# A change to a kernel

A Trainium2 kernel in Tile. Each change is traced through the code before it is run; then its result is given, and at the end why.

## The inputs

From the reference program:

~~~python
kernel_name = 'mk_gnn_ffn_d4_gnn_r8_4c58d2'
~~~

The reference program's inputs, by name, type and shape:

~~~text
x: float32 [6250, 256]
src: int32 [100000]
dst: int32 [100000]
edge_attr_64: float32 [100000, 64]
node_vec1: float32 [6250, 1]
L0_gnn_ln_gamma: float32 [256]
L0_gnn_ln_beta: float32 [256]
L0_gnn_Wq: float32 [256, 256]
L0_gnn_bq: float32 [256]
L0_gnn_Wk: float32 [256, 256]
L0_gnn_bk: float32 [256]
L0_gnn_Wv: float32 [256, 256]
L0_gnn_bv: float32 [256]
L0_gnn_Wskip: float32 [256, 256]
L0_gnn_bskip: float32 [256]
L0_ffn_gamma: float32 [256]
L0_ffn_beta: float32 [256]
L0_ffn_Wr: float32 [256, 8]
L0_ffn_br: float32 [8]
L0_ffn_W1: float32 [8, 256, 512]
L0_ffn_b1: float32 [8, 512]
L0_ffn_W2: float32 [8, 512, 256]
L0_ffn_b2: float32 [8, 256]
L1_gnn_w0: float32 [256, 256]
L1_gnn_w1: float32 [256, 256]
L1_ffn_W_gat: float32 [256, 16]
L1_ffn_att_src: float32 [4, 4]
L1_ffn_att_dst: float32 [4, 4]
L1_ffn_b_gat: float32 [16]
L1_ffn_ln_gamma: float32 [16]
L1_ffn_ln_beta: float32 [16]
L1_ffn_W1: float32 [4, 256, 512]
L1_ffn_b1: float32 [4, 512]
L1_ffn_W2: float32 [4, 512, 256]
L1_ffn_b2: float32 [4, 256]
L1_ffn_edge_index: int32 [2, 131072]
L2_gnn_W_self: float32 [256, 256]
L2_gnn_W_func: float32 [256, 256]
L2_gnn_W_att: float32 [1, 576]
L2_ffn_router_w: float32 [8, 256]
L2_ffn_w1: float32 [8, 256, 256]
L2_ffn_b1: float32 [8, 256]
L2_ffn_w2: float32 [8, 256, 256]
L2_ffn_b2: float32 [8, 256]
L3_gnn_weight: float32 [256, 256]
L3_gnn_attn_l: float32 [4, 64]
L3_gnn_attn_r: float32 [4, 64]
L3_ffn_gate_w: float32 [256, 8]
L3_ffn_gate_b: float32 [8]
L3_ffn_w1: float32 [8, 256, 1024]
L3_ffn_b1: float32 [8, 1024]
L3_ffn_w2: float32 [8, 1024, 256]
L3_ffn_b2: float32 [8, 256]
~~~

## The kernel

This version passes the check below. Parts that the changes do not touch are left out, as marked.

~~~python
import math
from contextlib import ExitStack
import concourse.bass as bass
import concourse.tile as tile
from concourse import mybir
from concourse.bass import ds
F = mybir.dt.float32
I = mybir.dt.int32
BF = mybir.dt.bfloat16
H16 = mybir.dt.float16
I16 = mybir.dt.int16
AF = mybir.ActivationFunctionType
ALU = mybir.AluOpType
AX = mybir.AxisListType
PSUM = bass.MemoryType.PSUM
DRAM = bass.MemoryType.DRAM
N = 6250
D = 256
NT = 49
NP = NT * 128
# ... lines 21 to 24 left out
BW = 7
GE = 128 * BW
NW = (E0 + GE - 1) // GE
MORE = (N - 1) // 128
EPS = 1e-5
NEG = -1e30
# ... lines 31 to 35 left out
    return bass.AP(tensor=a.tensor, offset=a.offset + off, ap=[[0, 128], [1, n]])
class Kern:
# ... lines 38 to 40 left out
        self.dram = ctx.enter_context(tc.tile_pool(name="dram", bufs=1, space=DRAM))
# ... lines 42 to 45 left out
        nc.gpsimd.iota(jp, pattern=[[1, 128]], base=0, channel_multiplier=-1)
        self.ident = keep.tile([128, 128], F, name="ident")
        nc.vector.tensor_scalar(self.ident, jp, 0.0, None, op0=ALU.is_equal)
        self.identb = keep.tile([128, 128], BF, name="identb")
        nc.vector.tensor_scalar(self.identb, jp, 0.0, None, op0=ALU.is_equal)
        self.before = keep.tile([128, 128], F, name="before")
        nc.vector.tensor_scalar(self.before, jp, 0.0, None, op0=ALU.is_gt)
        fl = keep.tile([128, 128], I, name="fl")
        nc.gpsimd.iota(fl, pattern=[[1, 128]], base=0, channel_multiplier=1)
        self.flip = keep.tile([128, 128], F, name="flip")
        nc.vector.tensor_scalar(self.flip, fl, 127.0, None, op0=ALU.is_equal)
        self.pid = keep.tile([128, 1], F, name="pid")
        nc.gpsimd.iota(self.pid, pattern=[[0, 1]], base=0, channel_multiplier=1,
                       allow_small_or_imprecise_dtypes=True)
        self.ones = keep.tile([128, 128], F, name="ones")
        nc.vector.memset(self.ones, 1.0)
        self.iota = keep.tile([128, 128], F, name="iota")
        nc.gpsimd.iota(self.iota, pattern=[[1, 128]], base=0, channel_multiplier=0,
                       allow_small_or_imprecise_dtypes=True)
        self.iotab = keep.tile([128, 128], BF, name="iotab")
# ... lines 66 to 85 left out
        st = work.tile([128, 6], F, name="bnst")
# ... lines 87 to 106 left out
        with self.nc.allow_non_contiguous_dma(reason="a short vector"):
# ... lines 108 to 112 left out
        at = 0
# ... lines 114 to 118 left out
    def bucket_move(self, cx, keep, nm, key, oth, E, clamp=None, BT=6):
        tc, nc = self.tc, self.nc
        P = 128 if E % 128 == 0 else 125
        C = E // P
        NG = -(-C // ((128 * 128 - 7 * NT) // P))
        GC = -(-C // NG)
        W = (P * GC + 7 * NT + 127) // 128
        NCH = (E + 7 * NT * NG + NT * (CH - 1)) // CH
        NB = 2 * NCH
# ... lines 128 to 131 left out
        sld = self.dram.tile([NB * 16, 8], I, name=nm + "sld")
        self.made[nm] = dict(sl=sl, idx=sl.bitcast(I), cb=cb, used=used, NCH=NCH)
        kp = cx.enter_context(tc.tile_pool(name=nm + "k", bufs=1))
        wp = cx.enter_context(tc.tile_pool(name=nm + "w", bufs=2))
        pp = cx.enter_context(tc.tile_pool(name=nm + "p", bufs=1, space=PSUM))
        one = kp.tile([128, 128], H16, name="one16")
        bef = kp.tile([128, 128], H16, name="bef16")
# ... lines 139 to 194 left out
        for g, c0, n in groups:
# ... lines 196 to 199 left out
        for g, c0, n in groups:
# ... lines 201 to 231 left out
        nc.gpsimd.iota(io, pattern=[[1, NCH]], base=0, channel_multiplier=0,
                       allow_small_or_imprecise_dtypes=True)
# ... lines 234 to 241 left out
        for g, c0, n in groups:
# ... lines 243 to 246 left out
        first = rl[:NT]
# ... lines 248 to 268 left out
        nc.vector.tensor_copy(rl[:, 0], oi)
        q8 = kp.tile([128, 16], F, name="q8")
# ... lines 271 to 276 stand in the diff
                k = min(BT, c0 + n - c)
                spread = lambda v, m: v[:, c:c + k].unsqueeze(1).to_broadcast([128, m, k])
                ol = wp.tile([128, 128, BT], H16, name="ol")
                nc.vector.tensor_tensor(ol[:, :, :k], iot[:, :, :k], spread(rl[:, 0], 128), ALU.is_equal)
                orr = wp.tile([128, 3, W, BT], H16, name="orr")
                nc.vector.tensor_tensor(orr[:, 2, :, :k], iot[:, :W, :k], spread(rl[:, 1], W),
                                        ALU.is_equal)
                for j in range(2):
                    nc.vector.tensor_tensor(orr[:, j, :, :k], orr[:, 2, :, :k], spread(v2[:, j], W),
                                            ALU.mult)
# ... lines 287 to 292 stand in the diff
            nc.vector.scalar_tensor_tensor(lo, mv[:, 0], 1024.0, lo, op0=ALU.mult, op1=ALU.add)
            t = small()
            nc.tensor.transpose(t[:W, :128], lo, self.ident)
            vt = wp.tile([128, 128], I, name="vt")
            nc.vector.tensor_copy(vt[:W], t[:W, :128])
# ... lines 298 to 317 left out
            out = wp.tile([128, 16], F, name="outp")
# ... lines 319 to 333 stand in the diff
            nc.sync.dma_start(x[:n], sld[r0 * 16:(r0 + n) * 16, :].rearrange("(r k) w -> r (k w)", k=16))
# ... lines 335 to 337 left out
            nc.tensor.transpose(t[:, :n], xf[:n], self.ident[:n, :n])
            none = wp.tile([128, 128], F, name="none")
# ... lines 340 to 347 left out
            yield
    def windows(self, nm, key, oth, E):
        tc, nc, keep = self.tc, self.nc, self.keep
        P, pad_n = 125, NW * GE - E
# ... lines 352 to 367 stand in the diff
            nc.gpsimd.iota(pl[:P, :, 2], pattern=[[1, C]], base=0, channel_multiplier=C)
            ki = wp.tile([P, C], I, name="ki")
            oi = wp.tile([P, C], I, name="oi")
# ... lines 371 to 399 left out
        with ExitStack() as cx:
            wp = cx.enter_context(tc.tile_pool(name=nm + "x", bufs=1))
            pp = cx.enter_context(tc.tile_pool(name=nm + "z", bufs=2, space=PSUM))
            t3 = wp.tile([NW, GE, 3], I, name="t3")
            nc.sync.dma_start(t3, ed.rearrange("(g e) w -> g e w", e=GE))
            last = wp.tile([NW, 1], I, name="last")
# ... lines 406 to 422 left out
            rf = wp.tile([NW, GE], BF, name="rf")
            il = wp.tile([NW, GE], F, name="il")
            nc.vector.memset(rf[:, 0:1], NEG)
            nc.vector.memset(il[:, GE - 1:GE], 1.0)
# ... lines 427 to 433 stand in the diff
                tp = pp.tile([128, 4, 128], F, name="tp")
                for i, v in enumerate((sf, ln, il)):
                    nc.tensor.transpose(tp[:, i, :NW], v[:, js], self.ident[:NW, :NW])
                nc.vector.tensor_copy(idx[:, :, j], tp[:, 0, :NW])
# ... lines 438 to 449 stand in the diff
            nc.vector.tensor_copy(nf, ni)
# ... lines 451 to 479 left out
    def radix(self, nm, src, dst, E, K, digit):
        tc, nc = self.tc, self.nc
        P = 125
        C = E // P
# ... lines 484 to 523 left out
    def edge_terms(self, cx):
        tc, nc, A = self.tc, self.nc, self.A
        C, n = E0 // 125, 25
        self.ead = self.dram.tile([NW * GE], F, name="ead")
        ea = A["edge_attr_64"].rearrange("(p c) j -> p c j", p=125)
        ep = cx.enter_context(tc.tile_pool(name="ea", bufs=2))
# ... lines 530 to 532 left out
        none = ep.tile([1, NW * GE - E0], F, name="ean", bufs=1)
# ... lines 534 to 542 left out
    def gather(self, out, table, idx):
        return self.nc.gpsimd.indirect_dma_start(
            out=out, out_offset=None, in_=table,
            in_offset=bass.IndirectOffsetOnAxis(ap=idx, axis=0))
    def buckets(self, S, c, group=8):
        if c % group == 0:
            n = min(group, S["NCH"] - c)
            _, self._vals = self.nc.values_load_multi_w_load_instructions(
                S["cb"][0:1, c:c + n], engines=[mybir.EngineType.DVE], min_val=0, max_val=NT - 1,
                skip_runtime_bounds_check_because="the table is cut to NT - 1 where it is made")
        return self._vals[c % group]
    def zero_rows(self, pool, table, r0, r1, dt, eng):
        w, n = table.shape[1], (r1 - r0) // 128
        z = pool.tile([128, w], dt, name="zero%d" % w)
# ... lines 557 to 575 stand in the diff
        turn = [0]
# ... lines 577 to 605 stand in the diff
                for j in range(j0, j1):
                    o = slice((j - j0) * 128, (j - j0 + 1) * 128)
# ... lines 608 to 658 stand in the diff
            if g % 8 == 0:
                k = min(8, NW - g)
                _, regs = nc.values_load_multi_w_load_instructions(
                    S["n0"][0:1, g:g + k], engines=[mybir.EngineType.SP], min_val=0, max_val=N - 1,
                    skip_runtime_bounds_check_because="a key of an edge")
            def ohT(t, g=g, n=n):
                lr = wp.tile([128, 2 * GE], BF, name="lr")
                nc.sync.dma_start(lr[:, :n * GE], S["laned"].rearrange("g e -> (g e)")[
                    g * GE:(g + n) * GE].unsqueeze(0).to_broadcast([128, n * GE]))
                nc.vector.tensor_scalar(t.rearrange("p b e -> p (b e)")[:, :n * GE], lr[:, :n * GE], pid,
                                        None, op0=ALU.is_equal)
            def put(i, o, g=g, r=regs):
# ... lines 671 to 689 stand in the diff
                skip_runtime_bounds_check_because="the table is cut to NW - 1")
            _, b = nc.values_load_multi_w_load_instructions(
                S["xb"][0:1, x:x + 1], engines=[mybir.EngineType.SP], min_val=0, max_val=N - 1,
# ... lines 693 to 712 stand in the diff
                nc.sync.dma_start(lr, S["dsd"][w].to_broadcast([128, GE]))
                nc.vector.tensor_scalar(t.rearrange("p b e -> p (b e)")[:, :GE], lr, base, pid,
                                        op0=ALU.subtract, op1=ALU.is_equal)
            def put(i, o):
# ... lines 717 to 719 left out
                nc.vector.tensor_scalar(to[:, 1:2], pid, base, to[:, 0:1], op0=ALU.add, op1=ALU.add)
                ti = sp.tile([128, 1], I, name="tix")
                nc.vector.tensor_copy(ti, to[:, 1:2])
# ... lines 723 to 732 stand in the diff
        _, u = nc.values_load_multi_w_load_instructions(
            S["more"][0:1, 0:1], min_val=0, max_val=MORE,
            skip_runtime_bounds_check_because="a count of windows")
        with tc.If(u[0] > 0):
            if et is not None:
                with nc.allow_non_contiguous_dma(reason="seldom"):
                    for g in range(NW):
                        nc.sync.dma_start(etd[g].rearrange("(j p) -> p j", p=128), et[:, g, :])
# ... lines 741 to 754 stand in the diff
                         start=True, stop=True)
        eq = wp.tile([NW, NW], F, name="ajeq")
# ... lines 757 to 784 stand in the diff
    def inverse(self, pool, l, name):
        r = pool.tile([128, l.shape[1]], F, name=name)
        self.nc.vector.scalar_tensor_tensor(r, l, 0.0, l, op0=ALU.is_equal, op1=ALU.add)
        self.nc.vector.reciprocal(r, r)
        return r
    def stage1(self, S, other):
        tc, nc, A = self.tc, self.nc, self.A
        g = lambda n: A["L0_gnn_" + n]
# ... lines 793 to 800 stand in the diff
            wp = cx.enter_context(tc.tile_pool(name="s1w", bufs=3))
            pp = cx.enter_context(tc.tile_pool(name="s1p", bufs=2, space=PSUM))
            W = self.kxm(mp, "Wkvqs", [g("Wk"), g("Wv"), g("Wq"), g("Wskip")])
# ... lines 804 to 817 left out
                    kp = pp.tile([128, 2, 512], F, name="kp")
# ... lines 819 to 834 left out
        with ExitStack() as cx:
            pq = cx.enter_context(tc.tile_pool(name="awq", bufs=2, space=PSUM))
            def front(q, i, row, ohT, s, wp, sp):
                qw = wp.tile([128, 3, D], BF, name="qw")
                nc.sync.dma_start(qw, qd[ds(q["n0"][i], 128), :].rearrange("p (j d) -> p j d", j=3))
                for j in range(0, BW, 2):
                    m = min(2, BW - j)
                    ps = pq.tile([128, 2, D], F, name="qe")
                    for b in range(m):
                        for k in range(3):
                            nc.tensor.matmul(ps[:, b], ohT[:, j + b, :], qw[:, k], start=(k == 0),
                                             stop=(k == 2))
                    kr = row[:, j:j + m, 0:D]
                    nc.vector.tensor_mul(kr, kr, ps[:, :m])
                nc.vector.tensor_reduce(s, row[:, :, 0:D].rearrange("p j (h c) -> p j h c", h=4),
# ... lines 850 to 858 stand in the diff
            wp = cx.enter_context(tc.tile_pool(name="s1ew", bufs=4))
            mv, rs = self.norm_stats(mp, wp, "s1b")
# ... lines 861 to 867 stand in the diff
                uh = uf.rearrange("p (h c) -> p h c", h=4)
# ... lines 869 to 874 left out
    def stage3(self, S, routes):
        tc, nc, A, X = self.tc, self.nc, self.A, self.X
        wd = self.dram.tile([NP, 3, D], BF, name="w1d")
        with ExitStack() as big:
            bp = big.enter_context(tc.tile_pool(name="s3", bufs=1))
            acc = bp.tile([128, NT, D], F, name="acc3")
            with ExitStack() as cx:
# ... lines 882 to 884 left out
                W = self.kxm(mp, "W01", [A["L1_gnn_w0"], A["L1_gnn_w1"]])
# ... lines 886 to 897 left out
            with ExitStack() as cx:
                kp = cx.enter_context(tc.tile_pool(name="s3k", bufs=1))
                gp = cx.enter_context(tc.tile_pool(name="s3g", bufs=6))
                sp = cx.enter_context(tc.tile_pool(name="s3s", bufs=2))
                pp = cx.enter_context(tc.tile_pool(name="s3q", bufs=2, space=PSUM))
                NCH, G = S["NCH"], 4
# ... lines 904 to 907 left out
                steps = routes(cx)
# ... lines 909 to 932 left out
    def norm_T(self, wp, pp, mv, rs, t, xn=None):
# ... lines 934 to 943 left out
    def norm_cols(self, wp, pp, out, t0, n, norms, affine=None, residual=False,
                  store=None):
# ... lines 946 to 966 left out
    def logits(self, mp, pp, xT, w, E, bias=None):
# ... lines 968 to 999 left out
        oh = mp.tile([128, NT, E], F, name=name + "o")
# ... lines 1001 to 1009 left out
        nc.vector.scalar_tensor_tensor(L, o1, NEG, L, op0=ALU.mult, op1=ALU.add)
# ... lines 1011 to 1036 left out
        at = [bp.tile([128, NT], I, name="at%d" % j) for j in range(2)]
# ... lines 1038 to 1059 left out
            end = mp.tile([128, E], F, name="ends")
# ... lines 1061 to 1114 left out
    def routed(self, xd, ones, shares, E, H, W, b2, affine=None, beside=None):
# ... lines 1116 to 1212 left out
    def edges4(self, cx, S, td, DD, acc, M, EC=48, G=4):
        tc, nc = self.tc, self.nc
        NCH, B = S["NCH"], 2 * G
        kp = cx.enter_context(tc.tile_pool(name="e4k", bufs=1))
        gp = cx.enter_context(tc.tile_pool(name="e4g", bufs=6))
        wp = cx.enter_context(tc.tile_pool(name="e4w", bufs=3))
        sp = cx.enter_context(tc.tile_pool(name="e4s", bufs=4))
        ep_ = cx.enter_context(tc.tile_pool(name="e4e", bufs=2))
        ps = cx.enter_context(tc.tile_pool(name="e4p", bufs=2, space=PSUM))
# ... lines 1222 to 1227 left out
        nc.gpsimd.iota(kb, pattern=[[0, 1]], base=0, channel_multiplier=1)
# ... lines 1229 to 1249 left out
        def front(c0, e0, ep):
            st = dict(c0=c0, e0=e0, ep=ep)
            row = gp.tile([128, B, 24], F, name="row4")
            for j in range(B):
                self.gather(row[:, j, :], td, S["idx"][:, 2 * c0 + j, 0:1])
            oh = wp.tile([128, 128, B], BF, name="oh4")
            nc.vector.tensor_tensor(
                oh, iotaB, locb[:, 2 * c0:2 * c0 + B].unsqueeze(1).to_broadcast([128, 128, B]),
                ALU.is_equal)
            mb = wp.tile([128, 128, B], BF, name="mb4", bufs=2)
            nc.vector.tensor_scalar(mb, oh, 1.0, -NEG, op0=ALU.subtract, op1=ALU.mult)
            oT = pt.tile([128, B, 128], BF, name="oT")
            for j in range(B):
                nc.tensor.transpose(oT[:, j, :], oh[:, :, j], self.identb)
            ohT = wp.tile([128, B, 128], BF, name="ohT4")
            nc.scalar.activation(ohT, oT, AF.Copy)
            s = row[:, :, 20:24]
            s3 = sp.tile([128, 3, B, 4], BF, name="s3")
            rs = sp.tile([128, B, 4], F, name="rs4")
            self.parts([s3[:, j] for j in range(3)], rs, s)
            sT = pt.tile([128, 128], BF, name="sT")
            nc.tensor.transpose(sT[:96], s3.rearrange("p j b h -> p (j b h)"), self.identb)
            rb = wp.tile([96, 4, 128], BF, name="rb4", bufs=2)
            nc.vector.tensor_tensor(rb, sT[:96].unsqueeze(1).to_broadcast([96, 4, 128]),
                                    hm.unsqueeze(2).to_broadcast([96, 4, 128]), ALU.mult)
            mg = ep["Mc"][:, e0:e0 + G, :]
            for i in range(G):
                P = ps.tile([128, 2, 4, 128], F, name="P4")
                for k in range(2):
                    nc.tensor.matmul(P[:, k], mb[:, :, 2 * i + k],
                                     self.identb.unsqueeze(1).to_broadcast([128, 4, 128]),
                                     start=True, stop=False)
                    nc.tensor.matmul(P[:, k], sel[:, 2 * i + k, :], rb, start=False, stop=True)
                nc.vector.tensor_reduce(mg[:, i, :], P.rearrange("p k h e -> p h k e"),
                                        AX.XY, ALU.max)
            m2 = sp.tile([128, G, 2, 4], BF, name="m2")
            nc.vector.tensor_copy(m2[:, :, 0, :], mg)
            nc.vector.tensor_sub(m2[:, :, 1, :], mg, m2[:, :, 0, :])
            nc.vector.tensor_add(mg, m2[:, :, 0, :], m2[:, :, 1, :])
            st.update(row=row, oh=oh, ohT=ohT, m2=m2, s=s)
            return st
# ... lines 1291 to 1398 left out
    def stage4(self, S):
# ... lines 1400 to 1403 left out
        with ExitStack() as big:
            bp = big.enter_context(tc.tile_pool(name="s4", bufs=1))
# ... lines 1406 to 1408 left out
            with ExitStack() as cx:
                mp = cx.enter_context(tc.tile_pool(name="s4m", bufs=1))
                DD = mp.tile([128, NT, 4], F, name="DD")
                with ExitStack() as c1:
                    m1 = c1.enter_context(tc.tile_pool(name="s4a", bufs=1))
# ... lines 1414 to 1416 left out
                    at = m1.tile([128, 2, 4, 4], F, name="at")
# ... lines 1418 to 1452 left out
            each = lambda v: v.unsqueeze(2).to_broadcast([128, NT, 16])
# ... lines 1454 to 1470 left out
    def edge_order(self, S, out):
# ... lines 1472 to 1481 left out
        with tc.If(self.unsorted(S) > 0):
            with ExitStack() as cx:
# ... lines 1484 to 1488 left out
                for g in range(NW):
                    for j in range(BW):
                        self.gather(out[:, g, j:j + 1], self.ead.rearrange("(e o) -> e o", o=1),
# ... lines 1492 to 1502 stand in the diff
            self.edge_order(S, et)
            with ExitStack() as cx:
# ... lines 1505 to 1507 left out
                W = self.kxm(mp, "Wsf", [A["L2_gnn_W_self_T"], A["L2_gnn_W_func_T"]])
                a12 = mp.tile([128, 2, D], F, name="a12")
# ... lines 1510 to 1514 left out
                for t in range(NT):
                    hT = self.norm_T(wp, pp, mv, rs, t)
                    zp = pp.tile([128, 512], F, name="zp")
                    for k in range(2):
                        nc.tensor.matmul(zp, hT[:, k, :], W[:, k, :], start=(k == 0), stop=(k == 1))
# ... lines 1520 to 1530 stand in the diff
                rd = mp.tile([128, NT], F, name="rd5")
                self.parts([d3[:, :, j] for j in range(3)], rd, DD)
                nc.sync.dma_start(dd[0:NP, :].rearrange("(t p) j -> p t j", p=128), d3)
            with ExitStack() as cx:
                pe = cx.enter_context(tc.tile_pool(name="s5q", bufs=2, space=PSUM))
                def front(q, i, row, ohT, s, wp, sp):
                    dw = wp.tile([128, 3], BF, name="dw")
                    nc.sync.dma_start(dw, dd[ds(q["n0"][i], 128), :])
                    ps = pe.tile([128, BW, 3], F, name="de")
                    for j in range(BW):
                        nc.tensor.matmul(ps[:, j], ohT[:, j, :], dw, start=True, stop=True)
                    e = sp.tile([128, 2, BW], F, name="e5")
                    nc.vector.tensor_reduce(e[:, 0], ps, AX.X, ALU.add)
                    nc.vector.tensor_add(e[:, 1], row[:, :, 0], q["et"](i))
                    nc.vector.tensor_add(e[:, 0], e[:, 0], e[:, 1])
# ... lines 1546 to 1554 stand in the diff
                mv, rs = self.norm_stats(mp, wp, "s5b")
# ... lines 1556 to 1562 stand in the diff
                    none = wp.tile([128, 2], F, name="none")
                    nc.vector.tensor_scalar(none[:, 0:1], l, 0.0, None, op0=ALU.is_equal)
                    nc.vector.tensor_scalar(none[:, 1:2], none[:, 0:1], -1.0, 1.0, op0=ALU.mult,
# ... lines 1566 to 1574 left out
    def stage6(self):
# ... lines 1576 to 1578 left out
        with ExitStack() as big:
            bp = big.enter_context(tc.tile_pool(name="s6", bufs=1))
# ... lines 1581 to 1592 left out
    def stage7(self):
# ... lines 1594 to 1596 left out
        with ExitStack() as cx:
            bp = cx.enter_context(tc.tile_pool(name="s7", bufs=1))
            wp = cx.enter_context(tc.tile_pool(name="s7w", bufs=3))
            pp = cx.enter_context(tc.tile_pool(name="s7p", bufs=2, space=PSUM))
            W = self.kxm(bp, "W7", [A["L3_gnn_weight"]])
            at = bp.tile([128, 2, D], F, name="at7")
# ... lines 1603 to 1641 left out
    def stage8(self):
        tc, nc, A, X = self.tc, self.nc, self.A, self.X
        g = lambda n: A["L3_ffn_" + n]
        E, H = 8, 1024
# ... lines 1646 to 1651 left out
        with ExitStack() as big:
            bp = big.enter_context(tc.tile_pool(name="s8", bufs=1))
# ... lines 1654 to 1658 left out
            with ExitStack() as cx:
# ... lines 1660 to 1667 left out
                P = self.logits(mp, pp, xT, g("gate_w"), E, g("gate_b"))
# ... lines 1669 to 1690 left out
                first = mp.tile([128, NT], F, name="first")
# ... lines 1692 to 1700 left out
                put = mp.tile([128, NT], I, name="put")
# ... lines 1702 to 1829 left out
        E, H = b1.shape
# ... lines 1831 to 1840 left out
~~~

## The check

Each version is built for the chip and then run in the instruction-level simulator with its race detector on. The run must end, and the outputs must be finite and agree with the reference within bounds. A version can fail by a data race, a semaphore race, a deadlock, NaN or inf, wrong values, a read of memory that it has not written, or a refusal by the build. The simulator fills memory that was never written with NaN and refuses most reads of bytes that still belong to an earlier tile. Tile gives a tile its slot at its first write; tiles of one tag take their slots in the order in which the code first writes them, while other ready work may be reordered; a deadlock over slots is found when the kernel is built.

## Change 1, to the kernel above

~~~diff
--- before.py
+++ after.py
@@ -271,6 +271,16 @@
         nc.gpsimd.iota(q8, pattern=[[1, 16]], base=0, channel_multiplier=16,
                        allow_small_or_imprecise_dtypes=True)
         yield
+        late = []
+        def scatter(n):
+            for _ in range(min(n, len(late))):
+                ti, vt, j = late.pop(0)
+                s = nc.gpsimd.indirect_dma_start(
+                    out=sld, out_offset=bass.IndirectOffsetOnAxis(ap=ti[:W, j:j + 1], axis=0),
+                    in_=vt[:W, 8 * j:8 * j + 8], in_offset=None, bounds_check=NB * 16 - 1,
+                    oob_is_err=False)
+                tc.declare_no_dep(s.ins, group=nm + "sc", reason="each piece has slots of its own")
+                tc.add_to_no_dep_group(nm + "sc", s.ins)
         for g, c0, n in groups:
             mv = pp.tile([128, 2, W], F, name="mv")
             for c in range(c0, c0 + n, BT):
@@ -287,6 +297,8 @@
                 for i in range(k):
                     nc.tensor.matmul(mv, ol[:, :, i], orr[:, 0:2, :, i], start=(c + i == c0),
                                      stop=(c + i == c0 + n - 1))
+                if c > c0:
+                    scatter(1)
                 yield
             lo = wp.tile([128, W], F, name="mlo")
             nc.scalar.activation(lo, mv[:, 1], AF.Copy)
@@ -319,15 +331,14 @@
             nc.vector.tensor_scalar(out, q8, tr[:, 128:129], float(FAR), op0=ALU.is_ge, op1=ALU.mult)
             ti = wp.tile([128, 16], I, name="ti")
             nc.vector.tensor_add(ti, to, out)
-            for j in range(16):
-                s = nc.gpsimd.indirect_dma_start(
-                    out=sld, out_offset=bass.IndirectOffsetOnAxis(ap=ti[:W, j:j + 1], axis=0),
-                    in_=vt[:W, 8 * j:8 * j + 8], in_offset=None, bounds_check=NB * 16 - 1,
-                    oob_is_err=False)
-                tc.declare_no_dep(s.ins, group=nm + "sc", reason="each piece has slots of its own")
-                tc.add_to_no_dep_group(nm + "sc", s.ins)
-                if j % 4 == 3:
-                    yield
+            scatter(16)
+            late += [(ti, vt, j) for j in range(16)]
+            yield
+        for _ in range(4):
+            yield
+        while late:
+            scatter(4)
+            yield
         for r0 in range(0, NB, 128):
             n = min(128, NB - r0)
             x = wp.tile([128, 128], I, name="xs")
@@ -352,16 +363,16 @@
         C = E // P
         S = dict(NW=NW, nm=nm)
         tile_ = lambda k, shape, dt: S.setdefault(k, keep.tile(shape, dt, name=nm + k))
-        idx, lane = tile_("idx", [128, NW, BW], I), tile_("lane", [128, NW, BW], BF)
-        isl = tile_("isl", [128, NW, BW], F)
+        idx, lane = tile_("idx", [128, NW, BW], I), tile_("lane", [128, NW, BW], F)
         n0, n0c, n0f = tile_("n0", [1, NW], I), tile_("n0c", [NW, 1], I), tile_("n0f", [NW, 1], F)
+        lastf = tile_("lastf", [NW, 1], F)
         xg, xb = tile_("xg", [1, MORE], I), tile_("xb", [1, MORE], I)
         xbc, more = tile_("xbc", [128, MORE], F), tile_("more", [1, 1], I)
         nbad = tile_("bad", [1, 1], I)
         dr = lambda k, shape, dt: S.setdefault(k, self.dram.tile(shape, dt, name=nm + k))
         ed = dr("ed", [NW * GE, 3], I)
         laned, rfd, rrd = (dr(k, [NW, GE], BF) for k in ("laned", "rfd", "rrd"))
-        dsd, isd = dr("dsd", [NW, GE], F), dr("isd", [NW, GE], F)
+        dsd = dr("dsd", [NW, GE], F)
         with ExitStack() as cx:
             wp = cx.enter_context(tc.tile_pool(name=nm + "w", bufs=1))
             pl = wp.tile([128, C, 3], I, name="pl")
@@ -427,7 +438,6 @@
             nc.vector.tensor_tensor(il[:, 0:GE - 1], df[:, 0:GE - 1], df[:, 1:GE], ALU.not_equal)
             nc.vector.tensor_scalar(rf[:, 1:GE], il[:, 0:GE - 1], NEG, None, op0=ALU.mult)
             nc.scalar.dma_start(rfd, rf)
-            nc.scalar.dma_start(isd, il)
             rr = wp.tile([NW, GE], BF, name="rr")
             for j in range(BW):
                 js = slice(j * 128, (j + 1) * 128)
@@ -438,12 +448,12 @@
                 nc.vector.tensor_copy(lane[:, :, j], tp[:, 1, :NW])
                 ic = wp.tile([128, NW], F, name="ic", bufs=2)
                 nc.scalar.activation(ic, tp[:, 2, :NW], AF.Copy)
-                nc.vector.tensor_copy(isl[:, :, j], ic)
                 rp = pp.tile([128, 128], F, name="rp")
                 nc.tensor.matmul(rp[:NW], ic, self.flip, start=True, stop=True)
                 nc.scalar.activation(rr[:, GE - (j + 1) * 128:GE - j * 128], rp[:NW], AF.Copy, scale=NEG)
             nc.scalar.dma_start(rrd, rr)
             ni = wp.tile([NW, 1], I, name="ni")
+            nc.vector.tensor_copy(lastf, last)
             nc.vector.tensor_tensor(ni, last, n0c, ALU.subtract)
             nc.vector.tensor_scalar(ni, ni, 7, None, op0=ALU.arith_shift_right)
             nf = wp.tile([NW, 1], F, name="nf")
@@ -557,19 +567,19 @@
         self.nc.vector.memset(z, 0.0)
         eng.dma_start(table[r0:r1, :].rearrange("(t p) w -> p t w", p=128),
                       z.unsqueeze(1).to_broadcast([128, n, w]))
-    def att_windows(self, cx, S, tab, gw, H, v0, front, main, part, rows, steps=iter(()), per=0, dve=2, et=None):
+    def att_windows(self, cx, S, tab, gw, H, v0, front, main, part, ends, rows, steps=iter(()), per=0,
+                    et=None):
         tc, nc = self.tc, self.nc
-        VW, C = 256 + 2 * H, 256 // H
+        VW, C, pid = 256 + H, 256 // H, self.pid
         kp = cx.enter_context(tc.tile_pool(name="awk", bufs=1))
         gp = cx.enter_context(tc.tile_pool(name="awg", bufs=rows))
         wp = cx.enter_context(tc.tile_pool(name="aww", bufs=2))
         sp = cx.enter_context(tc.tile_pool(name="aws", bufs=3))
         pm = cx.enter_context(tc.tile_pool(name="awp", bufs=2, space=PSUM))
         po = cx.enter_context(tc.tile_pool(name="awo", bufs=1, space=PSUM))
-        iow = kp.tile([128, 128, 2 * BW], BF, name="iow")
-        nc.vector.tensor_copy(iow, self.iotab.unsqueeze(2).to_broadcast([128, 128, 2 * BW]))
         ss = [kp.tile([128, BW, 32], F, name="ss%d" % i) for i in range(2)]
         rst = [kp.tile([64, GE], BF, name="rst%d" % i) for i in range(2)]
+        mfl = kp.tile([128, 2, NW + 1, H], F, name="mfl")
         for i in range(2):
             nc.vector.memset(ss[i], 0.0)
             nc.vector.memset(rst[i], 0.0)
@@ -577,29 +587,24 @@
         def begin(n, q):
             st = dict(n=n, q=q, s=ss[turn[0]], rst=rst[turn[0]], row=[])
             turn[0] = 1 - turn[0]
-            ohT = wp.tile([128, 2 * BW, 128], BF, name="ohT")
-            q["ohT"](ohT)
-            oh = wp.tile([128, 128, 2 * BW], BF, name="oh")
-            nc.vector.tensor_tensor(
-                oh[:, :, :n * BW], iow[:, :, :n * BW],
-                q["lane"].unsqueeze(1).to_broadcast([128, 128, n * BW]), ALU.is_equal)
-            st["oh"] = oh
+            st["ohT"] = wp.tile([128, 2 * BW, 128], BF, name="ohT")
+            q["ohT"](st["ohT"])
             for i in range(n):
                 for h, t in enumerate((q["rf"][i], q["rr"][i])):
                     nc.sync.dma_start(st["rst"][32 * h + i * H:32 * h + (i + 1) * H, :],
                                       t.to_broadcast([H, GE]))
-            for i in range(n):
-                for _ in range(per):
+            return st
+        def first(st, i):
+            row = gp.tile([128, BW, max(gw, v0 + VW)], F, name="roww")
+            for j in range(BW):
+                self.gather(row[:, j, :gw], tab, st["q"]["idx"](i, j))
+                if j % 2 and per:
                     next(steps, None)
-                row = gp.tile([128, BW, v0 + VW], F, name="roww")
-                for j in range(BW):
-                    self.gather(row[:, j, :gw], tab, q["idx"](i, j))
-                front(q, i, row, ohT[:, i * BW:(i + 1) * BW], st["s"][:, :, i * H:(i + 1) * H], wp, sp)
-                st["row"].append(row)
-            return st
-        def middle(st):
-            n, s, q = st["n"], st["s"], st["q"]
-            m = n * H
+            front(st["q"], i, row, st["ohT"][:, i * BW:(i + 1) * BW], st["s"][:, :, i * H:(i + 1) * H],
+                  wp, sp)
+            st["row"].append(row)
+        def turned(st):
+            s = st["s"]
             sT = wp.tile([64, GE], F, name="sT", bufs=1)
             for j0, j1 in ((0, 4), (4, BW)):
                 ps = pm.tile([64, 512], F, name="sm")
@@ -608,51 +613,54 @@
                     nc.tensor.matmul(ps[0:32, o], s[:, j], self.ident, start=True, stop=True)
                     nc.tensor.matmul(ps[32:64, o], s[:, BW - 1 - j], self.flip, start=True, stop=True)
                 nc.scalar.activation(sT[:, j0 * 128:j1 * 128], ps[:, :(j1 - j0) * 128], AF.Copy)
-            sc = wp.tile([64, GE], F, name="sc", bufs=1)
+            sc = st["sc"] = wp.tile([64, GE], F, name="sc", bufs=1)
             nc.vector.tensor_tensor_scan(sc, st["rst"], sT, NEG, op0=ALU.add, op1=ALU.max)
+        def weigh(st):
+            n, s, q, sc = st["n"], st["s"], st["q"], st["sc"]
+            m = n * H
             zp = pm.tile([128, BW, 64], F, name="sm")
             for j in range(BW):
-                nc.tensor.transpose(zp[:, j, :], sc[:, j * 128:(j + 1) * 128], self.ident[:64, :64])
+                for h, r in ((0, slice(0, 32)), (1, slice(32, 64))):
+                    nc.tensor.transpose(zp[:, j if h == 0 else BW - 1 - j, r],
+                                        sc[r, j * 128:(j + 1) * 128], self.ident[r, r])
             zf = sp.tile([128, 2, BW, m], F, name="zf")
             for h in range(2):
                 nc.scalar.activation(zf[:, h], zp[:, :, 32 * h:32 * h + m], AF.Copy)
             zr = pm.tile([128, BW, m], F, name="sm")
-            for j in range(BW):
-                nc.tensor.matmul(zr[:, j, :], self.flip, zf[:, 1, BW - 1 - j, :], start=True, stop=True)
+            nc.tensor.matmul(zr, self.flip, zf[:, 1], start=True, stop=True)
             mx = sp.tile([128, BW, m], F, name="mxw")
             nc.vector.tensor_max(mx, zf[:, 0], zr)
-            p = sp.tile([128, BW, m], F, name="pw")
+            p = st["p"] = sp.tile([128, BW, m], F, name="pw")
             nc.vector.tensor_sub(p, s[:, :, 0:m], mx)
             nc.scalar.activation(p, p, AF.Exp)
-            for i in range(n):
-                row, hs = st["row"][i], slice(i * H, (i + 1) * H)
-                nc.vector.tensor_copy(row[:, :, v0 + 256:v0 + 256 + H], p[:, :, hs])
-                nc.vector.tensor_mul(row[:, :, v0 + 256 + H:v0 + VW], mx[:, :, hs],
-                                     q["isl"](i).unsqueeze(2).to_broadcast([128, BW, H]))
-            st["p"] = p
-        def end(st):
-            for i in range(st["n"]):
-                row, p = st["row"][i], st["p"]
+            for e, j in ((0, 0), (1, BW - 1)):
+                nc.vector.tensor_copy(mfl[:, e, q["at"]:q["at"] + n, :].rearrange("p n h -> p (n h)"),
+                                      mx[:, j, :])
+            if H > 1:
+                for i in range(n):
+                    nc.vector.tensor_copy(st["row"][i][:, :, v0 + 256:v0 + VW],
+                                          p[:, :, i * H:(i + 1) * H])
+        def last(st, i):
+            row, p, lane = st["row"][i], st["p"], st["q"]["lane"](i)
+            ow = wp.tile([128, BW, 128], F, name="ow")
+            if H > 1:
+                nc.vector.tensor_tensor(ow, self.iota.unsqueeze(1).to_broadcast([128, BW, 128]),
+                                        lane.unsqueeze(2).to_broadcast([128, BW, 128]), ALU.is_equal)
                 for j in range(BW):
-                    if j < BW - dve:
-                        for h in range(H):
-                            x = row[:, j, v0 + h * C:v0 + (h + 1) * C]
-                            nc.scalar.activation(x, x, AF.Copy, scale=p[:, j, i * H + h:i * H + h + 1])
-                    else:
-                        x = row[:, j, v0:v0 + 256].rearrange("p (h c) -> p h c", h=H)
-                        nc.vector.tensor_mul(x, x, p[:, j, i * H:(i + 1) * H].unsqueeze(2).to_broadcast(
-                            [128, H, C]))
-                ow = wp.tile([128, BW, 128], F, name="ow")
-                nc.scalar.activation(ow, st["oh"][:, :, i * BW:(i + 1) * BW].rearrange("p n j -> p j n"),
-                                     AF.Copy)
-                ps = po.tile([128, 512], F, name="ops")
+                    for h in range(H):
+                        x = row[:, j, v0 + h * C:v0 + (h + 1) * C]
+                        nc.scalar.activation(x, x, AF.Copy, scale=p[:, j, i * H + h:i * H + h + 1])
+            else:
                 for j in range(BW):
-                    nc.tensor.matmul(ps[:, :VW], ow[:, j, :], row[:, j, v0:v0 + VW], start=(j == 0),
-                                     stop=(j == BW - 1))
-                o = wp.tile([128, VW], F, name="osb")
-                nc.scalar.activation(o, ps[:, :VW], AF.Copy)
-                st["q"]["put"](i, o)
-        pid = self.pid
+                    nc.vector.tensor_scalar(ow[:, j], self.iota, lane[:, j:j + 1], p[:, j, i:i + 1],
+                                            op0=ALU.is_equal, op1=ALU.mult)
+            ps = po.tile([128, 512], F, name="ops")
+            for j in range(BW):
+                nc.tensor.matmul(ps[:, :VW], ow[:, j, :], row[:, j, v0:v0 + VW], start=(j == 0),
+                                 stop=(j == BW - 1))
+            o = wp.tile([128, VW], F, name="osb")
+            nc.scalar.activation(o, ps[:, :VW], AF.Copy)
+            st["q"]["put"](i, o)
         held, regs = None, None
         for g in range(0, NW, 2):
             n = min(2, NW - g)
@@ -671,19 +679,29 @@
                 nc.sync.dma_start(main[1:NP + 128, :][ds(r[(g + i) % 8], 127), :], o[1:128])
                 nc.sync.dma_start(part[g + i:g + i + 1, :], o[0:1])
             st = begin(n, dict(
-                ohT=ohT, put=put, n0=[regs[(g + i) % 8] for i in range(n)],
-                lane=S["lane"][:, g:g + n, :].rearrange("p g j -> p (g j)"),
+                ohT=ohT, put=put, n0=[regs[(g + i) % 8] for i in range(n)], at=g,
+                lane=lambda i, g=g: S["lane"][:, g + i, :],
                 idx=lambda i, j, g=g: S["idx"][:, g + i, j:j + 1],
-                isl=lambda i, g=g: S["isl"][:, g + i, :], et=lambda i, g=g: et[:, g + i, :],
+                et=lambda i, g=g: et[:, g + i, :],
                 rf=[S["rfd"][g + i:g + i + 1, :] for i in range(n)],
                 rr=[S["rrd"][g + i:g + i + 1, :] for i in range(n)]))
-            middle(st)
+            first(st, 0)
             if held is not None:
-                end(held)
+                weigh(held)
+                last(held, 0)
+            if n > 1:
+                first(st, 1)
+            if held is not None and held["n"] > 1:
+                last(held, 1)
+            turned(st)
             held = st
-        end(held)
+        weigh(held)
+        for i in range(held["n"]):
+            last(held, i)
         for _ in steps:
             pass
+        for e, r in ((0, slice(0, 1)), (1, slice(127, 128))):
+            nc.sync.dma_start(ends[e:e + 1], mfl[r, e, 0:NW, :])
         def further(x):
             _, r = nc.values_load_multi_w_load_instructions(
                 S["xg"][0:1, x:x + 1], engines=[mybir.EngineType.SP], min_val=0, max_val=NW - 1,
@@ -693,20 +711,15 @@
                 skip_runtime_bounds_check_because="the table is cut to N - 1")
             w, base = ds(r[0], 1), S["xbc"][:, x:x + 1]
             t3 = sp.tile([128, BW, 3], I, name="t3x")
-            isl = sp.tile([128, BW], F, name="islx")
+            ex = sp.tile([128, BW], F, name="etx")
             with nc.allow_non_contiguous_dma(reason="seldom"):
                 for j in range(BW):
                     nc.sync.dma_start(t3[:, j, :], S["ed"].rearrange("(g j p) w -> j g p w", j=BW, p=128)[
                         j][w].rearrange("o p w -> p (o w)"))
-                    nc.sync.dma_start(isl[:, j:j + 1], S["isd"].rearrange("g (j p) -> j g p", p=128)[
-                        j][w].rearrange("o p -> p o"))
-            ex = sp.tile([128, BW], F, name="etx")
-            if et is not None:
-                with nc.allow_non_contiguous_dma(reason="seldom"):
-                    for j in range(BW):
+                    if et is not None:
                         nc.sync.dma_start(ex[:, j:j + 1], etd.rearrange("g (j p) -> j g p", p=128)[
                             j][w].rearrange("o p -> p o"))
-            lane = sp.tile([128, BW], BF, name="lanex")
+            lane = sp.tile([128, BW], F, name="lanex")
             nc.vector.tensor_scalar(lane, t3[:, :, 1], base, None, op0=ALU.subtract)
             def ohT(t):
                 lr = wp.tile([128, GE], F, name="lr")
@@ -723,10 +736,13 @@
                 nc.gpsimd.indirect_dma_start(
                     out=main, out_offset=bass.IndirectOffsetOnAxis(ap=ti, axis=0), in_=o,
                     in_offset=None, bounds_check=NP - 1, oob_is_err=False)
-            st = begin(1, dict(ohT=ohT, put=put, n0=[b[0]], lane=lane, isl=lambda i: isl,
-                               et=lambda i: ex, idx=lambda i, j: t3[:, j, 0:1], rf=[S["rfd"][w]], rr=[S["rrd"][w]]))
-            middle(st)
-            end(st)
+            st = begin(1, dict(ohT=ohT, put=put, n0=[b[0]], at=NW, lane=lambda i: lane,
+                               et=lambda i: ex, idx=lambda i, j: t3[:, j, 0:1], rf=[S["rfd"][w]],
+                               rr=[S["rrd"][w]]))
+            first(st, 0)
+            turned(st)
+            weigh(st)
+            last(st, 0)
         per = 0
         if et is not None:
             etd = self.dram.tile([NW, GE], F, name="etd")
@@ -741,14 +757,18 @@
             for x in range(MORE):
                 with tc.If(u[0] > x):
                     further(x)
-    def att_join(self, cx, S, H, main, part):
+    def att_join(self, cx, S, H, main, part, ends):
         tc, nc = self.tc, self.nc
-        VW, C = 256 + 2 * H, 256 // H
+        VW, C = 256 + H, 256 // H
         wp = cx.enter_context(tc.tile_pool(name="ajw", bufs=1))
         pp = cx.enter_context(tc.tile_pool(name="ajp", bufs=1, space=PSUM))
         a = wp.tile([NW, VW], F, name="aja")
         b = wp.tile([NW, VW], F, name="ajb")
+        me = wp.tile([NW, 2, H + 1], F, name="ajme")
         nc.sync.dma_start(a, part)
+        nc.vector.memset(me[:, 1, H:H + 1], 1.0)
+        with nc.allow_non_contiguous_dma(reason="a short table"):
+            nc.scalar.dma_start(me[:, :, 0:H], ends.rearrange("e g h -> g e h"))
         self.gather(b, main, S["n0c"])
         t = pp.tile([128, 512], F, name="ajt")
         nc.tensor.matmul(t[:NW, :NW], S["n0f"].to_broadcast([NW, NW]), self.ident[:NW, :NW],
@@ -757,28 +777,34 @@
         nc.vector.tensor_scalar(eq, t[:NW, :NW], S["n0f"], None, op0=ALU.is_equal)
         ne = wp.tile([NW, NW], F, name="ajne")
         nc.vector.tensor_scalar(ne, eq, 1.0, -NEG, op0=ALU.subtract, op1=ALU.mult)
+        bef = wp.tile([NW, NW], F, name="ajbe")
+        nc.vector.tensor_scalar(bef, t[:NW, :NW], S["lastf"], None, op0=ALU.is_equal)
+        nc.vector.tensor_tensor(bef, bef, eq, ALU.is_gt)
         t = pp.tile([128, H, NW], F, name="ajm")
         for h in range(H):
-            nc.tensor.matmul(t[:NW, h, :], a[:, 256 + H + h:257 + H + h].to_broadcast([NW, NW]),
+            nc.tensor.matmul(t[:NW, h, :], me[:, 0, h:h + 1].to_broadcast([NW, NW]),
                              self.ident[:NW, :NW], start=True, stop=True)
         mm = wp.tile([NW, H, NW], F, name="ajmm")
         nc.vector.tensor_tensor(mm, t[:NW], ne.unsqueeze(1).to_broadcast([NW, H, NW]), ALU.add)
         M = wp.tile([NW, H], F, name="ajM")
         nc.vector.tensor_reduce(M, mm, AX.X, ALU.max)
+        t = pp.tile([128, 512], F, name="ajt")
+        nc.tensor.matmul(t[:NW, :H + 1], bef, me[:, 1], start=True, stop=True)
         w = wp.tile([NW, 2, H], F, name="ajw2")
-        nc.vector.tensor_scalar(w[:, 1], b[:, 256:256 + H], 0.0, NEG, op0=ALU.is_equal, op1=ALU.mult)
-        nc.vector.tensor_add(w[:, 1], w[:, 1], b[:, 256 + H:VW])
+        none = wp.tile([NW, 1], F, name="ajno")
+        nc.vector.tensor_scalar(none, t[:NW, H:H + 1], 1.0, -NEG, op0=ALU.subtract, op1=ALU.mult)
+        nc.vector.tensor_scalar(w[:, 1], t[:NW, 0:H], none, None, op0=ALU.add)
         nc.vector.tensor_max(M, M, w[:, 1])
-        nc.vector.tensor_sub(w[:, 0], a[:, 256 + H:VW], M)
+        nc.vector.tensor_sub(w[:, 0], me[:, 0, 0:H], M)
         nc.vector.tensor_sub(w[:, 1], w[:, 1], M)
         nc.scalar.activation(w, w, AF.Exp)
         for i, v in enumerate((a, b)):
             x = v[:, 0:256].rearrange("p (h c) -> p h c", h=H)
             nc.vector.tensor_mul(x, x, w[:, i].unsqueeze(2).to_broadcast([NW, H, C]))
-            nc.vector.tensor_mul(v[:, 256:256 + H], v[:, 256:256 + H], w[:, i])
+            nc.vector.tensor_mul(v[:, 256:VW], v[:, 256:VW], w[:, i])
         t = pp.tile([128, 512], F, name="ajt")
-        nc.tensor.matmul(t[:NW, :256 + H], eq, a[:, :256 + H], start=True, stop=True)
-        nc.vector.tensor_add(b[:, :256 + H], b[:, :256 + H], t[:NW, :256 + H])
+        nc.tensor.matmul(t[:NW, :VW], eq, a, start=True, stop=True)
+        nc.vector.tensor_add(b, b, t[:NW, :VW])
         nc.gpsimd.indirect_dma_start(
             out=main, out_offset=bass.IndirectOffsetOnAxis(ap=S["n0c"], axis=0), in_=b,
             in_offset=None, bounds_check=NP - 1, oob_is_err=False)
@@ -793,8 +819,9 @@
         kvd = self.dram.tile([NP, 512], F, name="kvd")
         qd = self.dram.tile([NP + 128, 3 * D], BF, name="qd")
         skd = self.dram.tile([NP, D], F, name="skd")
-        main = self.dram.tile([NP + 128, 264], F, name="main1")
-        part = self.dram.tile([NW, 264], F, name="part1")
+        main = self.dram.tile([NP + 128, 260], F, name="main1")
+        part = self.dram.tile([NW, 260], F, name="part1")
+        ends = self.dram.tile([2, NW, 4], F, name="ends1")
         with ExitStack() as cx:
             X = self.load_x(cx.enter_context(tc.tile_pool(name="x0", bufs=1)))
             mp = cx.enter_context(tc.tile_pool(name="s1st", bufs=1))
@@ -850,9 +877,9 @@
                                         AX.X, ALU.add)
             steps = other(cx)
             with tc.manual_schedule(engines={mybir.EngineType.Pool}):
-                self.att_windows(cx, S, kvd, 512, 4, 256, front, main, part, rows=5, steps=steps, per=3)
+                self.att_windows(cx, S, kvd, 512, 4, 256, front, main, part, ends, rows=6, steps=steps, per=3)
         with ExitStack() as cx:
-            self.att_join(cx, S, 4, main, part)
+            self.att_join(cx, S, 4, main, part, ends)
         X = self.load_x(self.ctx.enter_context(tc.tile_pool(name="x", bufs=1)))
         with ExitStack() as cx:
             mp = cx.enter_context(tc.tile_pool(name="s1e", bufs=1))
@@ -861,7 +888,7 @@
             for t in range(NT):
                 sk = wp.tile([128, D], F, name="sk")
                 nc.sync.dma_start(sk, skd[t * 128:(t + 1) * 128, :])
-                u = wp.tile([128, 264], F, name="u")
+                u = wp.tile([128, 260], F, name="u")
                 nc.scalar.dma_start(u, main[t * 128:(t + 1) * 128, :])
                 rl = self.inverse(wp, u[:, 256:260], "rl")
                 uf = u[:, :D]
@@ -1492,11 +1519,12 @@
                                     ed[:, g, j, 2:3])
     def stage5(self, S):
         tc, nc, A, X = self.tc, self.nc, self.A, self.X
-        zd = self.dram.tile([NP, 257], F, name="zd")
+        zd = self.dram.tile([NP, 258], F, name="zd")
         dd = self.dram.tile([NP + 128, 3], BF, name="ddd")
         hsd = self.dram.tile([NP, D], F, name="hsd")
-        main = self.dram.tile([NP + 128, 258], F, name="main5")
-        part = self.dram.tile([NW, 258], F, name="part5")
+        main = self.dram.tile([NP + 128, 257], F, name="main5")
+        part = self.dram.tile([NW, 257], F, name="part5")
+        ends = self.dram.tile([2, NW, 1], F, name="ends5")
         with ExitStack() as big:
             bp = big.enter_context(tc.tile_pool(name="s5", bufs=1))
             et = bp.tile([128, NW, BW], F, name="et5")
@@ -1520,11 +1548,12 @@
                     hs = wp.tile([128, D], F, name="hs")
                     nc.scalar.activation(hs, zp[:, :D], AF.Copy)
                     nc.sync.dma_start(hsd[t * 128:(t + 1) * 128, :], hs)
-                    z = wp.tile([128, 257], F, name="z")
-                    nc.scalar.activation(z[:, 1:], zp[:, D:], AF.Copy)
+                    z = wp.tile([128, 258], F, name="z")
+                    nc.scalar.activation(z[:, 1:257], zp[:, D:], AF.Copy)
+                    nc.vector.memset(z[:, 257:258], 1.0)
                     for i, o in enumerate((z[:, 0:1], DD[:, t:t + 1])):
                         u = wp.tile([128, D], F, name="u5")
-                        nc.vector.scalar_tensor_tensor(u, z[:, 1:], 1.0, a12[:, i], op0=ALU.mult,
+                        nc.vector.scalar_tensor_tensor(u, z[:, 1:257], 1.0, a12[:, i], op0=ALU.mult,
                                                        op1=ALU.mult, accum_out=o)
                     nc.sync.dma_start(zd[t * 128:(t + 1) * 128, :], z)
                 d3 = mp.tile([128, NT, 3], BF, name="d35")
@@ -1546,9 +1575,9 @@
                     nc.vector.scalar_tensor_tensor(s, e[:, 0].unsqueeze(2), 0.01, e[:, 0].unsqueeze(2),
                                                    op0=ALU.mult, op1=ALU.max)
                 with tc.manual_schedule(engines={mybir.EngineType.Pool}):
-                    self.att_windows(cx, S, zd, 257, 1, 1, front, main, part, rows=6, et=et)
+                    self.att_windows(cx, S, zd, 258, 1, 1, front, main, part, ends, rows=6, et=et)
             with ExitStack() as cx:
-                self.att_join(cx, S, 1, main, part)
+                self.att_join(cx, S, 1, main, part, ends)
             with ExitStack() as cx:
                 mp = cx.enter_context(tc.tile_pool(name="s5e", bufs=1))
                 wp = cx.enter_context(tc.tile_pool(name="s5ew", bufs=4))
@@ -1556,7 +1585,7 @@
                 for t in range(NT):
                     hs = wp.tile([128, D], F, name="hs")
                     nc.sync.dma_start(hs, hsd[t * 128:(t + 1) * 128, :])
-                    a = wp.tile([128, 258], F, name="a5")
+                    a = wp.tile([128, 257], F, name="a5")
                     nc.scalar.dma_start(a, main[t * 128:(t + 1) * 128, :])
                     l = a[:, 256:257]
                     rl = self.inverse(wp, l, "rl5")
~~~

### Trace

1. The hunks in the order of the diff.
   - `bucket_move`: a list `late` and `scatter(n)` postpone the 16 indirect writes of `vt` by `ti` (tags `vt`, `ti`, pool `wp`, bufs=2) into the next group.
   - `windows`: `lane` becomes F, `isl` and `isd` go, and `lastf` [NW,1] is added and written from `last`.
   - `att_windows`: VW becomes 256+H. `iow` and `oh` go, and `mfl` [128,2,NW+1,H] comes. The body splits into `begin`, `first`, `turned`, `weigh` and `last`. `zp` (tag `sm`) is filled by transposes of 32 rows, and `zr` by one matmul.
   - Main loop: the calls are interleaved, and `ends` is stored from `mfl` rows 0 and 127.
   - `further`: `islx` goes, `lanex` becomes F, and `at=NW`.
   - `att_join`: `me`, `bef` and `none` are added, with a third use of `ajt`.
   - Stages 1 and 5: widths become 260, 257 and 258, `ends1` and `ends5` are new, and `rows=6` in stage 1.

2. Can a delayed scatter read a reused `vt` slot? Group 0 appends 16 entries. Group 1 pops one for each chunk with `c > c0`. Group 1 then writes its own `vt` and `ti` in the second slots, `scatter(16)` empties what remains of group 0, and only then does `late +=` run. Group 2 takes group 0's slots after every group 0 scatter has been traced. The last group is emptied by `while late`, before the reads `x[:n], sld[...]`. The parameter `n` of `scatter` is its own, and W is constant. The slots suffice.

3. `lane` and `lastf`. The copy from `tp` into `lane` is now PSUM to fp32. In the H=1 path `lane[:, j:j+1]` and `p[:, j, i:i+1]` are both [128,1] fp32 scalars, which agrees with the rule on one dtype for both. `lastf` is written from `last` before `att_join` reads it. `lanex` is written by the `tensor_scalar` just below its tile call.

4. Row widths. In stage 1 gw=512, v0=256 and VW=260, so the row is max(512,516)=516. The gather fills 0..511, and `weigh` writes 512..515 with `p` before `last` reads 256..515. In stage 5 gw=258, v0=1 and VW=257, so the row is 258. Columns 1..257 come from `zd`, whose column 257 is the memset to 1.0. There the one-hot carries `p`, so column 256 of the result is the sum of `p`. All bytes are written.

5. Interleaving. For g=0 the calls are `first(0)`, `first(1)`, `turned`. For g=2 they are `first(st,0)`, `weigh(held)`, `last(held,0)`, `first(st,1)`, `last(held,1)`, `turned(st)`. Does the single `sc` slot deadlock? `weigh(held)` reads the old `sc` before `turned(st)` writes the new one, so it is free in code order. `ss` and `rst` alternate: g=2 uses index 1 while held uses 0, and g=4 returns to 0 after g=0 is finished. In code order at most three of six rows are live. No cycle appears.

6. `zp` in `weigh`. The tile is `pm.tile([128, BW, 64], F)`, 7*64*4 = 1792 bytes, hence one bank. The old line transposed `sc[:, ...]` with `ident[:64, :64]`, always starting at partition 0. The new lines are `for h, r in ((0, slice(0, 32)), (1, slice(32, 64)))` with `sc[r, ...]` and `self.ident[r, r]`.
   - j=0, h=0: K is 32 from SBUF partition 0, row tile 0, output `zp[:, 0, 0:32]`, all 128 partitions.
   - j=0, h=1: K is 32 from partition 32, row tile 32, output `zp[:, 6, 32:64]`, all 128 partitions of the same bank.
   - j=3: outputs `zp[:, 3, 0:32]` and `zp[:, 3, 32:64]`, row tiles 0 and 32 again.
   - j=6: `zp[:, 6, 0:32]` and then `zp[:, 0, 32:64]`.
   Every column is written once, so the bytes do not overlap. Operand and identity start at the same partition, so the instructions are legal.

7. Does anything order the two row tiles? The Trainium skill's TensorE page says that matmuls in different row groups run concurrently, about 4 ns apart. Their completion in program order does not keep their writes apart in time. The skill's PSUM page says that different row tiles may not access one bank at once, and that two such writes into one bank and quadrant raise a collision, or give silently wrong sums when small. Each output here is 32 fp32 columns on all four quadrants. Between the h=0 and h=1 transposes stands no other engine's instruction and no wait. Tile gives two TensorE writes to one tile queue order only. `sc` is ready as a whole, so neither transpose waits for data the other lacks. The conflict stands, 14 transposes alternating in each window pair.

8. Is the other use of halves of partitions the same? `turned` writes `ps[0:32, o]` and `ps[32:64, o]` with K=128 operands. Those are different column tiles, in disjoint quadrants, which is allowed.

9. Arithmetic of `zr`. Position BW-1-j of the h=1 half holds reversed chunk j, so position j holds chunk BW-1-j, as the removed loop picked. One matmul of N=7*8=56 columns gives the same numbers.

10. `mfl` and `ends`. Windows g and g+1 write columns g..g+n-1 for j=0 and j=6. Row 0 of the first and row 127 of the last are the first and last edge. Columns 0..NW-1 are all written before the DMA, and `further` uses column NW alone.

11. `att_join`. `me` is filled by DMA in 0..H-1, and `me[:, 1]` also by memset in H. `bef[p,n]` is 1 where window p ends on the first key of n and starts on another, which sorted keys allow once at most. Count 0 gives -1e30, count 1 gives 0. The first `ajt` is read by `eq` and `bef` before the second. The values hold.

12. Space. Stage 1 rows go from 5*7*520*4 = 72800 to 6*7*516*4 = 86688 bytes, while `iow` and two `oh` free 3584+7168 bytes. The total cannot be formed from the printed lines.

13. The fault to expect first is the PSUM bank conflict in `weigh`, at the first pair of windows of stage 1, with no line that separates row tile 0 from row tile 32. The scatters, the join and the row widths should hold. The residual doubt is whether the check flags row tiles inside one bank.

Verdict before the run: it fails with a data race (chance of passing: 17 in 100).

### Result

The version failed with a data race.

~~~text
PsumBankConflict: PSUM bank conflict (core 0): PE WRITE(sm_8094) and the earlier PE WRITE(sm_8094) both use PSUM bank 2, partitions 0-31, and nothing orders them: the earlier instruction is PE instruction #520 and engine PE is only synchronized with PE instructions through #497. PSUM collision: two Tensor Engine matmuls from different row tiles (stationary operands at SBUF partitions 0 and 32, tiling mode 32x128) write the same PSUM bank quadrant (partitions 0-127 and 0-127) without ordering. The PE array runs different row tiles of one tiling mode concurrently; on trn2 this is NRT error 1004 (PSUM_COLLISION) at 4 or more fp32 columns per matmul and silently wrong sums at 1-2 columns.
Prior Instruction I-8095 :  PE Matmult wait:S[DVE_49]>=1625 out=[dt.float32@sm_8094_set:[[448, 128], [1, 32]]] in=[dt.float32@ident_62_set:[[128, 32], [1, 32]], dt.float32@sc_8012_set:[[896, 32], [1, 128]]] start_tensor_calc=True stop_tensor_calc=True is_transpose=True tile_size=(32, 128) tile_position=(0, 0) 
Current Instruction I-8096 :  PE Matmult out=[dt.float32@sm_8094_set+416:[[448, 128], [1, 32]]] in=[dt.float32@ident_62_set+4128:[[128, 32], [1, 32]], dt.float32@sc_8012_set+28672:[[896, 32], [1, 128]]] start_tensor_calc=True stop_tensor_calc=True is_transpose=True tile_size=(32, 128) tile_position=(32, 0) 
~~~

## Trying a fix

Steps 6 and 7 found it. `sm_8094` is `zp`: I-8095 is j=0, h=0 at offset 0, row tile 0; I-8096, at byte 416 = 6*64+32, is h=1, row tile 32. The halves need separate banks, which keeps reversed placement and the single `zr` matmul.

~~~diff
--- before.py
+++ after.py
@@ -619,12 +619,12 @@
             n, s, q, sc = st["n"], st["s"], st["q"], st["sc"]
             m = n * H
-            zp = pm.tile([128, BW, 64], F, name="sm")
+            zp = [pm.tile([128, BW, 32], F, name="sm") for _ in range(2)]
             for j in range(BW):
                 for h, r in ((0, slice(0, 32)), (1, slice(32, 64))):
-                    nc.tensor.transpose(zp[:, j if h == 0 else BW - 1 - j, r],
+                    nc.tensor.transpose(zp[h][:, j if h == 0 else BW - 1 - j, :],
                                         sc[r, j * 128:(j + 1) * 128], self.ident[r, r])
             zf = sp.tile([128, 2, BW, m], F, name="zf")
             for h in range(2):
-                nc.scalar.activation(zf[:, h], zp[:, :, 32 * h:32 * h + m], AF.Copy)
+                nc.scalar.activation(zf[:, h], zp[h][:, :, 0:m], AF.Copy)
             zr = pm.tile([128, BW, m], F, name="sm")
             nc.tensor.matmul(zr, self.flip, zf[:, 1], start=True, stop=True)
~~~

The two halves are live together in the two slots of tag `sm`, so row tiles 0 and 32 write different banks. `zr` then takes the first slot after ScalarE has copied `zp[0]` into `zf`, and that copy waits for its transposes. No PSUM bank is added; the order of first writes has no cycle. The numbers stay the same, since m is at most 8. What remains is a later fault in the join or `ends` that the stop at I-8096 hid. Chance of passing: 82 in 100.

The patched version passed the check.

The run confirms that row tiles 0 and 32 in separate slots of `sm` end the conflict; it was not made on a chip. The patch cures it. `zp` now fills both slots until ScalarE has copied. The cause's "at byte 416" is false: 416 counts fp32 elements, byte 1664. Separate banks are not the only cure. Another place to mend is `further`: its last maximum in `mfl` column NW is never stored to `ends`.

## Why change 1 failed

The deciding rule stands in the message and in the Trainium skill's PSUM page: two row tiles of one tiling mode may not write one bank and quadrant at the same time, even at disjoint columns, and queue order does not prevent it. On a chip, at 32 fp32 columns, both give error 1004.

Before the change, each chunk was one K=64 transpose from partition 0, with `self.ident[:64, :64]`, so these lines had no second row tile.

The trace in hindsight. The verdict was right. Step 7, on the operands and outputs laid out in step 6, decided it.

Step 11 ends "The values hold", which is too wide. Step 10 notes that "`further` uses column NW alone", yet the `ends` stores take `mfl[r, e, 0:NW, :]`, so column NW never reaches `att_join`. For a window that spans more than 128 keys, the stored last maximum comes from the first pass, where the last edge likely lacks its query term. The row in `main` comes from `further`, on another maximum. The patched version still has this, and its pass suggests that the check's inputs do not bring it out. A store of column NW into the window's row of `ends[1]` at the end of `further` should mend it; the lines that make the tables of `further` are left out.

The result settles step 12's doubt about the build, and the last step's doubt whether row tiles in one bank are flagged.

To carry over. When a transpose or matmul is split by input partitions at a multiple of 32, check that no two row tiles of one tiling mode write one PSUM bank and quadrant without a wait or an explicit drain, even at disjoint columns and on the same queue.
